# DLRM tower: per-group interaction pipeline with 32×32 Gram blocks, an SBUF slot buffer split between two engines, early context matmuls and merged id offsets

A Trainium2 kernel in raw Bass, reviewed for correctness before it was run.

## The reference

~~~python
import numpy as np
import jax
import jax.numpy as jnp
def _softmax(x, axis=-1):
    return jax.nn.softmax(x, axis=axis)
def _gelu(x):
    return jax.nn.gelu(x, approximate=True)
def _silu(x):
    return jax.nn.silu(x)
def _sigmoid(x):
    return jax.nn.sigmoid(x)
def _layernorm(x, axis=-1, eps=1e-05):
    m = jnp.mean(x, axis=axis, keepdims=True)
    v = jnp.var(x, axis=axis, keepdims=True)
    return (x - m) / jnp.sqrt(v + eps)
def _scatter_add(tgt, idx, src, axis=0):
    return tgt.at[idx].add(src)
def _segment_sum(src, seg, n):
    return jax.ops.segment_sum(src, seg, n)
kernel_name = 'mk_dlrm_tower_d1_rec_r8_1dcc26'
def setup_inputs(seed: int=0):
    np.random.seed(seed)
    _w = jnp.asarray
    def _rec_inputs():
        import jax
        import jax.numpy as jnp
        _tk = jax.random.key(seed)
        dense_ctx = jax.random.normal(jax.random.fold_in(_tk, 190), (512, 16), jnp.float32)
        ids = jnp.stack([jax.random.randint(jax.random.fold_in(_tk, 200 + f), (512,), 0, v, jnp.int32) for f, v in enumerate([12500, 1250, 12500, 1000, 12500, 1250, 1250, 1250, 1250, 12500, 12500, 1250, 1000, 1000, 1250, 1250, 12500, 12500, 1250, 1000, 12500, 1250, 1250, 1250, 1000, 1250, 1250, 1250, 1000, 1000, 1000, 1250])], axis=1)
        tbl_0 = 0.05 * jax.random.normal(jax.random.fold_in(_tk, 500 + 0), (12500, 256), jnp.float32)
        tbl_1 = 0.05 * jax.random.normal(jax.random.fold_in(_tk, 500 + 1), (1250, 256), jnp.float32)
        tbl_2 = 0.05 * jax.random.normal(jax.random.fold_in(_tk, 500 + 2), (12500, 256), jnp.float32)
        tbl_3 = 0.05 * jax.random.normal(jax.random.fold_in(_tk, 500 + 3), (1000, 256), jnp.float32)
        tbl_4 = 0.05 * jax.random.normal(jax.random.fold_in(_tk, 500 + 4), (12500, 256), jnp.float32)
        tbl_5 = 0.05 * jax.random.normal(jax.random.fold_in(_tk, 500 + 5), (1250, 256), jnp.float32)
        tbl_6 = 0.05 * jax.random.normal(jax.random.fold_in(_tk, 500 + 6), (1250, 256), jnp.float32)
        tbl_7 = 0.05 * jax.random.normal(jax.random.fold_in(_tk, 500 + 7), (1250, 256), jnp.float32)
        tbl_8 = 0.05 * jax.random.normal(jax.random.fold_in(_tk, 500 + 8), (1250, 256), jnp.float32)
        tbl_9 = 0.05 * jax.random.normal(jax.random.fold_in(_tk, 500 + 9), (12500, 256), jnp.float32)
        tbl_10 = 0.05 * jax.random.normal(jax.random.fold_in(_tk, 500 + 10), (12500, 256), jnp.float32)
        tbl_11 = 0.05 * jax.random.normal(jax.random.fold_in(_tk, 500 + 11), (1250, 256), jnp.float32)
        tbl_12 = 0.05 * jax.random.normal(jax.random.fold_in(_tk, 500 + 12), (1000, 256), jnp.float32)
        tbl_13 = 0.05 * jax.random.normal(jax.random.fold_in(_tk, 500 + 13), (1000, 256), jnp.float32)
        tbl_14 = 0.05 * jax.random.normal(jax.random.fold_in(_tk, 500 + 14), (1250, 256), jnp.float32)
        tbl_15 = 0.05 * jax.random.normal(jax.random.fold_in(_tk, 500 + 15), (1250, 256), jnp.float32)
        tbl_16 = 0.05 * jax.random.normal(jax.random.fold_in(_tk, 500 + 16), (12500, 256), jnp.float32)
        tbl_17 = 0.05 * jax.random.normal(jax.random.fold_in(_tk, 500 + 17), (12500, 256), jnp.float32)
        tbl_18 = 0.05 * jax.random.normal(jax.random.fold_in(_tk, 500 + 18), (1250, 256), jnp.float32)
        tbl_19 = 0.05 * jax.random.normal(jax.random.fold_in(_tk, 500 + 19), (1000, 256), jnp.float32)
        tbl_20 = 0.05 * jax.random.normal(jax.random.fold_in(_tk, 500 + 20), (12500, 256), jnp.float32)
        tbl_21 = 0.05 * jax.random.normal(jax.random.fold_in(_tk, 500 + 21), (1250, 256), jnp.float32)
        tbl_22 = 0.05 * jax.random.normal(jax.random.fold_in(_tk, 500 + 22), (1250, 256), jnp.float32)
        tbl_23 = 0.05 * jax.random.normal(jax.random.fold_in(_tk, 500 + 23), (1250, 256), jnp.float32)
        tbl_24 = 0.05 * jax.random.normal(jax.random.fold_in(_tk, 500 + 24), (1000, 256), jnp.float32)
        tbl_25 = 0.05 * jax.random.normal(jax.random.fold_in(_tk, 500 + 25), (1250, 256), jnp.float32)
        tbl_26 = 0.05 * jax.random.normal(jax.random.fold_in(_tk, 500 + 26), (1250, 256), jnp.float32)
        tbl_27 = 0.05 * jax.random.normal(jax.random.fold_in(_tk, 500 + 27), (1250, 256), jnp.float32)
        tbl_28 = 0.05 * jax.random.normal(jax.random.fold_in(_tk, 500 + 28), (1000, 256), jnp.float32)
        tbl_29 = 0.05 * jax.random.normal(jax.random.fold_in(_tk, 500 + 29), (1000, 256), jnp.float32)
        tbl_30 = 0.05 * jax.random.normal(jax.random.fold_in(_tk, 500 + 30), (1000, 256), jnp.float32)
        tbl_31 = 0.05 * jax.random.normal(jax.random.fold_in(_tk, 500 + 31), (1250, 256), jnp.float32)
        _rk = jax.random.fold_in(_tk, 7)
        W_top1 = 0.0441942 * jax.random.normal(jax.random.fold_in(_tk, 801), (512, 512), jnp.float32)
        W_top2 = 0.0441942 * jax.random.normal(jax.random.fold_in(_tk, 802), (512, 256), jnp.float32)
        W_top3 = 0.0625 * jax.random.normal(jax.random.fold_in(_tk, 803), (256, 1), jnp.float32)
        b_top1 = jnp.zeros((512,), jnp.float32)
        b_top2 = jnp.zeros((256,), jnp.float32)
        return (dense_ctx, ids, tbl_0, tbl_1, tbl_2, tbl_3, tbl_4, tbl_5, tbl_6, tbl_7, tbl_8, tbl_9, tbl_10, tbl_11, tbl_12, tbl_13, tbl_14, tbl_15, tbl_16, tbl_17, tbl_18, tbl_19, tbl_20, tbl_21, tbl_22, tbl_23, tbl_24, tbl_25, tbl_26, tbl_27, tbl_28, tbl_29, tbl_30, tbl_31, W_top1, b_top1, W_top2, b_top2, W_top3)
    dense_ctx, ids, tbl_0, tbl_1, tbl_2, tbl_3, tbl_4, tbl_5, tbl_6, tbl_7, tbl_8, tbl_9, tbl_10, tbl_11, tbl_12, tbl_13, tbl_14, tbl_15, tbl_16, tbl_17, tbl_18, tbl_19, tbl_20, tbl_21, tbl_22, tbl_23, tbl_24, tbl_25, tbl_26, tbl_27, tbl_28, tbl_29, tbl_30, tbl_31, W_top1, b_top1, W_top2, b_top2, W_top3 = _rec_inputs()
    def _L0_rec_setup():
        import jax, jax.numpy as jnp
        import numpy as np
        B, N, D = (1024, 32, 256)
        key = jax.random.key(seed)
        x = jax.random.normal(key, (B, N, D), dtype=jnp.float32)
        return {'x': x}
    _L0_rec_all = _L0_rec_setup()
    _L0_rec_in = {k: v for k, v in _L0_rec_all.items() if k in ()}
    del _L0_rec_all
    return {'dense_ctx': dense_ctx, 'ids': ids, 'tbl_0': tbl_0, 'tbl_1': tbl_1, 'tbl_2': tbl_2, 'tbl_3': tbl_3, 'tbl_4': tbl_4, 'tbl_5': tbl_5, 'tbl_6': tbl_6, 'tbl_7': tbl_7, 'tbl_8': tbl_8, 'tbl_9': tbl_9, 'tbl_10': tbl_10, 'tbl_11': tbl_11, 'tbl_12': tbl_12, 'tbl_13': tbl_13, 'tbl_14': tbl_14, 'tbl_15': tbl_15, 'tbl_16': tbl_16, 'tbl_17': tbl_17, 'tbl_18': tbl_18, 'tbl_19': tbl_19, 'tbl_20': tbl_20, 'tbl_21': tbl_21, 'tbl_22': tbl_22, 'tbl_23': tbl_23, 'tbl_24': tbl_24, 'tbl_25': tbl_25, 'tbl_26': tbl_26, 'tbl_27': tbl_27, 'tbl_28': tbl_28, 'tbl_29': tbl_29, 'tbl_30': tbl_30, 'tbl_31': tbl_31, 'W_top1': W_top1, 'b_top1': b_top1, 'W_top2': W_top2, 'b_top2': b_top2, 'W_top3': W_top3}
def reference(dense_ctx, ids, tbl_0, tbl_1, tbl_2, tbl_3, tbl_4, tbl_5, tbl_6, tbl_7, tbl_8, tbl_9, tbl_10, tbl_11, tbl_12, tbl_13, tbl_14, tbl_15, tbl_16, tbl_17, tbl_18, tbl_19, tbl_20, tbl_21, tbl_22, tbl_23, tbl_24, tbl_25, tbl_26, tbl_27, tbl_28, tbl_29, tbl_30, tbl_31, W_top1, b_top1, W_top2, b_top2, W_top3):
    import jax
    import jax.numpy as jnp
    def _L0_rec_ref(x):
        import jax, jax.numpy as jnp
        import numpy as np
        B, N, D = (1024, 32, 256)
        b, n, d = x.shape
        iu, ju = jnp.triu_indices(n, k=1)
        dots = jnp.einsum('bnd,bmd->bnm', x, x)
        return dots[:, iu, ju]
    e = jnp.stack([tbl_0[ids[:, 0]], tbl_1[ids[:, 1]], tbl_2[ids[:, 2]], tbl_3[ids[:, 3]], tbl_4[ids[:, 4]], tbl_5[ids[:, 5]], tbl_6[ids[:, 6]], tbl_7[ids[:, 7]], tbl_8[ids[:, 8]], tbl_9[ids[:, 9]], tbl_10[ids[:, 10]], tbl_11[ids[:, 11]], tbl_12[ids[:, 12]], tbl_13[ids[:, 13]], tbl_14[ids[:, 14]], tbl_15[ids[:, 15]], tbl_16[ids[:, 16]], tbl_17[ids[:, 17]], tbl_18[ids[:, 18]], tbl_19[ids[:, 19]], tbl_20[ids[:, 20]], tbl_21[ids[:, 21]], tbl_22[ids[:, 22]], tbl_23[ids[:, 23]], tbl_24[ids[:, 24]], tbl_25[ids[:, 25]], tbl_26[ids[:, 26]], tbl_27[ids[:, 27]], tbl_28[ids[:, 28]], tbl_29[ids[:, 29]], tbl_30[ids[:, 30]], tbl_31[ids[:, 31]]], axis=1)
    z = _L0_rec_ref(e)
    z = z.reshape(z.shape[0], -1)
    h = jnp.concatenate([z, dense_ctx], axis=1)
    h = jnp.maximum(h @ W_top1 + b_top1, 0.0)
    h = jnp.maximum(h @ W_top2 + b_top2, 0.0)
    y = h @ W_top3
    return y
_drawn_inputs = setup_inputs
def setup_inputs(seed=0):
    import zlib
    import numpy as np
    out = dict(_drawn_inputs(seed))
    spreads = {'b_top1': (0.0, 0.1), 'b_top2': (0.0, 0.1)}
    factors = {}
    for name, (base, spread) in spreads.items():
        noise = np.random.default_rng([zlib.crc32(name.encode()), seed]).standard_normal(out[name].shape)
        drawn = base * np.exp(spread * noise) if base else spread * noise
        out[name] = jnp.asarray(drawn.astype(out[name].dtype))
    for name, factor in factors.items():
        out[name] = (out[name] * factor).astype(out[name].dtype)
    return out
~~~

## The kernel before

This version passed the check below.

~~~python
from contextlib import ExitStack
import concourse.bass as bass
import numpy as np
from concourse import mybir
F32 = mybir.dt.float32
I32 = mybir.dt.int32
ALU = mybir.AluOpType
ACT = mybir.ActivationFunctionType
P = 128
B = 512
F = 32
D = 256
KD = D // P
CTX = 16
H1, H2 = 512, 256
KH1, KH2 = H1 // P, H2 // P
J = P // F
N = 128
NQ = B // N
G = N // J
PAIRS = G // 2
UNIT = 4
UNITS = PAIRS // UNIT
SLOTS = 16
XT_SLOTS = 4
S = F // 2
Q = 4
MM = S // Q
LANE = np.arange(F)[:, None]
SLOT = np.arange(S)[None, :]
TAKES_UPPER = np.where(LANE < S, LANE >= SLOT, LANE - S < SLOT)
def quarters(engine, quarter):
    quarter(0, True)
    with engine.Fori(0, NQ - 2) as turn:
        quarter(turn + 1, False)
    quarter(NQ - 1, False)
def dlrm_tower(nc, table, ids, base, eye, takes_upper, ctx_t, w1z, w1c, b1, w2, b2, w3, y):
    with ExitStack() as stack:
        def sbuf(name, shape, dt=F32):
            return stack.enter_context(nc.sbuf_tensor(name, shape, dt))
        def psum(name, shape):
            return stack.enter_context(nc.psum_tensor(name, shape, F32))
        def sem(name):
            return stack.enter_context(nc.semaphore(name))
        ids_sb = sbuf("ids_sb", [P, B // J], I32)
        base_sb = sbuf("base_sb", [P, B // J], I32)
        row_number = sbuf("row_number", [P, B // J], I32)
        rows = sbuf("rows", [P, SLOTS, D])
        identity = sbuf("identity", [P, P])
        upper_sb = sbuf("upper_sb", [P, S, 2 * UNIT], I32)
        xt = sbuf("xt", [P, XT_SLOTS, 2, KD, P])
        z = sbuf("z", [P, MM, N])
        ctx_sb = sbuf("ctx_sb", [CTX, B])
        w1z_sb = sbuf("w1z_sb", [P, MM, H1])
        w1c_sb = sbuf("w1c_sb", [CTX, H1])
        w2_sb = sbuf("w2_sb", [P, KH1, H2])
        w3_sb = sbuf("w3_sb", [P, KH2])
        b1_sb = sbuf("b1_sb", [P, KH1])
        b2_sb = sbuf("b2_sb", [P, KH2])
        h1_sb = sbuf("h1_sb", [P, KH1, N])
        h2_sb = sbuf("h2_sb", [P, KH2, N])
        y_sb = sbuf("y_sb", [1, B])
        xt_ps = [psum(f"xt_ps{i}", [P, 2, KD, P]) for i in range(2)]
        gram_ps = [psum(f"gram_ps{i}", [P, 2 * UNIT, P]) for i in range(2)]
        mlp_ps = [psum(f"mlp_ps{i}", [P, 4, N]) for i in range(2)]
        h1_ps = [mlp_ps[k % 2][:, k // 2, :] for k in range(KH1)]
        h2_ps = [mlp_ps[k % 2][:, 2, :] for k in range(KH2)]
        y_ps = mlp_ps[0][0:1, 3, :]
        ids_loaded = sem("ids_loaded")
        base_loaded = sem("base_loaded")
        identity_loaded = sem("identity_loaded")
        upper_loaded = sem("upper_loaded")
        ctx_loaded = sem("ctx_loaded")
        w1_loaded = sem("w1_loaded")
        b1_loaded = sem("b1_loaded")
        w2_loaded = sem("w2_loaded")
        b2_loaded = sem("b2_loaded")
        w3_loaded = sem("w3_loaded")
        numbered = sem("numbered")
        rows_landed = [sem(f"rows_landed{i}") for i in range(SLOTS)]
        rows_transposed = sem("rows_transposed")
        xt_ready = [sem("xt_even_ready"), sem("xt_odd_ready")]
        gram_ready = sem("gram_ready")
        z_lower_ready = sem("z_lower_ready")
        z_lower_seen = sem("z_lower_seen")
        z_ready = sem("z_ready")
        h1_done = sem("h1_done")
        h1_ready = sem("h1_ready")
        h2_done = sem("h2_done")
        h2_ready = sem("h2_ready")
        y_done = sem("y_done")
        y_ready = sem("y_ready")
        y_stored = sem("y_stored")
        block = stack.enter_context(nc.Block())
        @block.sync
        def _(sp):
            sp.dma_start(ids_sb[:], ids).then_inc(ids_loaded, 16)
            sp.dma_start(identity[:], eye).then_inc(identity_loaded, 16)
            sp.dma_start(upper_sb[:], takes_upper).then_inc(upper_loaded, 16)
            sp.dma_start(ctx_sb[:], ctx_t).then_inc(ctx_loaded, 16)
            sp.dma_start(w1c_sb[:], w1c).then_inc(ctx_loaded, 16)
            sp.dma_start(w1z_sb[:], w1z).then_inc(w1_loaded, 16)
            sp.dma_start(b1_sb[:], b1).then_inc(b1_loaded, 16)
            sp.dma_start(w2_sb[:], w2.rearrange("(k p) n -> p k n", p=P)).then_inc(w2_loaded, 16)
            sp.dma_start(b2_sb[:], b2).then_inc(b2_loaded, 16)
            sp.dma_start(w3_sb[:], w3).then_inc(w3_loaded, 16)
            sp.wait_ge(y_ready, NQ)
            sp.dma_start(y.rearrange("b o -> o b"), y_sb[:]).then_inc(y_stored, 16)
            sp.wait_ge(y_stored, 16)
        @block.gpsimd
        def _(pool):
            pool.wait_ge(numbered, 1)
            for n in range(B // J):
                if n >= SLOTS:
                    pool.wait_ge(rows_transposed, n + 1 - SLOTS)
                nc.gpsimd.indirect_dma_start(
                    rows[:, n % SLOTS, :], None, table,
                    bass.IndirectOffsetOnAxis(ap=row_number[:, n:n + 1], axis=0),
                ).then_inc(rows_landed[n % SLOTS], 16)
        def copy_xt(engine, copy, t, i, first):
            if not first or i >= XT_SLOTS:
                engine.wait_ge(gram_ready, t * PAIRS + (i + 1 - XT_SLOTS))
            engine.wait_ge(rows_transposed, t * G + 2 * (i + 1))
            copy(xt[:, i % XT_SLOTS], xt_ps[i % 2][:]).then_inc(xt_ready[i % 2], 1)
        def regroup_steps(u, j):
            to = z[:].rearrange("p m (g j) -> p m g j", j=J)
            dots = gram_ps[u % 2][F * j:F * j + F, :, F * j:F * j + F].rearrange("p g (c m q) -> p c m g q", c=2, q=Q)
            upper = upper_sb[F * j:F * j + F].rearrange("p (m q) g -> p m q g", q=Q)
            for q in range(Q):
                yield (to[F * q:F * q + F, :, 2 * UNIT * u:2 * UNIT * (u + 1), j], dots[:, 0, :, :, q],
                       dots[:, 1, :, :, q], upper[:, :, q, :])
        @block.vector
        def _(dve):
            def regroup_upper(t, u):
                dve.wait_ge(upper_loaded, 16)
                for j in range(J):
                    dve.wait_ge(z_lower_ready, t * (UNITS * J) + (u * J + j + 1)).then_inc(z_lower_seen, 1)
                    for z_to, _, upper_dots, upper in regroup_steps(u, j):
                        last = nc.vector.copy_predicated(z_to, upper, upper_dots)
                last.then_inc(z_ready, 1)
            def relu2(t):
                dve.wait_ge(b2_loaded, 16)
                for k in range(KH2):
                    dve.wait_ge(h2_done, t * KH2 + (k + 1))
                    nc.vector.tensor_scalar(h2_sb[:, k, :], h2_ps[k], b2_sb[:, k:k + 1], 0.0, ALU.add,
                                            ALU.max).then_inc(h2_ready, 1)
            def keep_y(t):
                dve.wait_ge(y_done, t + 1)
                nc.vector.tensor_copy(y_sb[0:1, bass.ds(t * N, N)], y_ps).then_inc(y_ready, 1)
            def quarter(t, first):
                for i in range(0, PAIRS, 2):
                    copy_xt(dve, nc.vector.tensor_copy, t, i, first)
                    if i == 0 and not first:
                        regroup_upper(t - 1, UNITS - 1)
                    if i and i % UNIT == 0:
                        regroup_upper(t, i // UNIT - 1)
                    if i == 4 and not first:
                        relu2(t - 1)
                    if i == 6 and not first:
                        keep_y(t - 1)
            dve.wait_ge(ids_loaded, 16)
            dve.wait_ge(base_loaded, 16)
            nc.vector.tensor_tensor(row_number[:], ids_sb[:], base_sb[:], ALU.add).then_inc(numbered, 1)
            quarters(nc.vector, quarter)
            regroup_upper(NQ - 1, UNITS - 1)
            relu2(NQ - 1)
            keep_y(NQ - 1)
        @block.scalar
        def _(act):
            def regroup_lower(t, u):
                act.wait_ge(gram_ready, t * PAIRS + UNIT * (u + 1))
                for j in range(J):
                    for z_to, lower_dots, _, _ in regroup_steps(u, j):
                        last = nc.scalar.copy(z_to, lower_dots)
                    last.then_inc(z_lower_ready, 1)
            def relu1(t):
                act.wait_ge(b1_loaded, 16)
                for k in range(KH1):
                    act.wait_ge(h1_done, t * KH1 + (k + 1))
                    nc.scalar.activation(h1_sb[:, k, :], h1_ps[k], ACT.Relu,
                                         bias=b1_sb[:, k:k + 1]).then_inc(h1_ready, 1)
            def quarter(t, first):
                if not first:
                    regroup_lower(t - 1, UNITS - 1)
                for i in range(1, PAIRS, 2):
                    copy_xt(act, nc.scalar.copy, t, i, first)
                    if i == 1 and not first:
                        relu1(t - 1)
                    if i % UNIT == 3 and i < PAIRS - 1:
                        regroup_lower(t, i // UNIT)
            act.dma_start(base_sb[:], base).then_inc(base_loaded, 16)
            quarters(nc.scalar, quarter)
            regroup_lower(NQ - 1, UNITS - 1)
            relu1(NQ - 1)
        @block.tensor
        def _(pe):
            def transposes(t, i, first):
                if not first or i >= 2:
                    pe.wait_ge(xt_ready[i % 2], t * (PAIRS // 2) + i // 2)
                for r in range(2):
                    g = 2 * i + r
                    pe.wait_ge(rows_landed[g % SLOTS], t * (G // SLOTS * 16) + (g // SLOTS + 1) * 16)
                    for k in range(KD):
                        last = nc.tensor.transpose(xt_ps[i % 2][:, r, k, :], rows[:, g % SLOTS, k * P:(k + 1) * P],
                                                   identity[:])
                    last.then_inc(rows_transposed, 1)
            def gram(t, i, first):
                u = i // UNIT
                pe.wait_ge(xt_ready[i % 2], t * (PAIRS // 2) + (i // 2 + 1))
                if i % UNIT == 0 and (u >= 2 or not first):
                    pe.wait_ge(z_ready, t * UNITS + (u - 1))
                for r in range(2):
                    for k in range(KD):
                        x = xt[:, i % XT_SLOTS, r, k, :]
                        last = nc.tensor.matmul(gram_ps[u % 2][:, 2 * (i % UNIT) + r, :], x, x, start=(k == 0),
                                                stop=(k == KD - 1))
                last.then_inc(gram_ready, 1)
            def layer1(t):
                pe.wait_ge(ctx_loaded, 32)
                pe.wait_ge(w1_loaded, 16)
                pe.wait_ge(z_ready, (t + 1) * UNITS)
                for n in range(KH1):
                    if n >= 2:
                        pe.wait_ge(h1_ready, t * KH1 + (n - 1))
                    for m in range(MM):
                        nc.tensor.matmul(h1_ps[n], w1z_sb[:, m, n * P:(n + 1) * P], z[:, m, :], start=(m == 0),
                                         stop=False)
                    nc.tensor.matmul(h1_ps[n], w1c_sb[:, n * P:(n + 1) * P], ctx_sb[:, bass.ds(t * N, N)],
                                     start=False, stop=True).then_inc(h1_done, 1)
            def layer2(t):
                pe.wait_ge(w2_loaded, 16)
                pe.wait_ge(h1_ready, t * KH1 + (KH1 - 1))
                for n in range(KH2):
                    for k in range(KH1):
                        if n == 0 and k == KH1 - 1:
                            pe.wait_ge(h1_ready, t * KH1 + KH1)
                        last = nc.tensor.matmul(h2_ps[n], w2_sb[:, k, n * P:(n + 1) * P], h1_sb[:, k, :],
                                                start=(k == 0), stop=(k == KH1 - 1))
                    last.then_inc(h2_done, 1)
            def layer3(t):
                pe.wait_ge(w3_loaded, 16)
                for k in range(KH2):
                    pe.wait_ge(h2_ready, t * KH2 + (k + 1))
                    last = nc.tensor.matmul(y_ps, w3_sb[:, k:k + 1], h2_sb[:, k, :], start=(k == 0),
                                            stop=(k == KH2 - 1))
                last.then_inc(y_done, 1)
            def quarter(t, first):
                for i in range(PAIRS):
                    transposes(t, i, first)
                    if i:
                        gram(t, i - 1, first)
                    elif not first:
                        gram(t - 1, PAIRS - 1, False)
                    if not first:
                        if i == 2:
                            layer1(t - 1)
                        if i == 3:
                            layer2(t - 1)
                        if i == 5:
                            layer3(t - 1)
            pe.wait_ge(identity_loaded, 16)
            quarters(nc.tensor, quarter)
            gram(NQ - 1, PAIRS - 1, False)
            layer1(NQ - 1)
            layer2(NQ - 1)
            layer3(NQ - 1)
def kernel(**inputs):
    import concourse.bacc as bacc
    from concourse.bass_utils import run_bass_kernel_spmd
    tables = [np.asarray(inputs[f"tbl_{f}"]) for f in range(F)]
    first_row = np.concatenate([[0], np.cumsum([t.shape[0] for t in tables])[:-1]]).astype(np.int32)
    w1 = np.asarray(inputs["W_top1"])
    pair_row = np.zeros((F, F), np.int64)
    pair_row[np.triu_indices(F, k=1)] = np.arange(F * (F - 1) // 2)
    w1z = np.zeros((P, MM, H1), w1.dtype)
    for lane in range(F):
        for slot in range(S):
            other = slot + S * int(TAKES_UPPER[lane, slot])
            if lane != other and not (lane >= S and other == lane - S):
                w1z[F * (slot % Q) + lane, slot // Q] = w1[pair_row[min(lane, other), max(lane, other)]]
    arrays = {
        "table": np.concatenate(tables),
        "ids": np.ascontiguousarray(np.asarray(inputs["ids"]).reshape(B // J, P).T),
        "base": np.repeat(np.tile(first_row, J)[:, None], B // J, axis=1),
        "eye": np.eye(P, dtype=np.float32),
        "takes_upper": np.repeat(np.tile(TAKES_UPPER.astype(np.int32), (J, 1))[:, :, None], 2 * UNIT, axis=2),
        "ctx_t": np.ascontiguousarray(np.asarray(inputs["dense_ctx"]).T),
        "w1z": w1z,
        "w1c": np.ascontiguousarray(w1[F * (F - 1) // 2:]),
        "b1": np.ascontiguousarray(np.asarray(inputs["b_top1"]).reshape(KH1, P).T),
        "w2": np.asarray(inputs["W_top2"]),
        "b2": np.ascontiguousarray(np.asarray(inputs["b_top2"]).reshape(KH2, P).T),
        "w3": np.ascontiguousarray(np.asarray(inputs["W_top3"]).reshape(KH2, P).T),
    }
    nc = bacc.Bacc("TRN2", target_bir_lowering=False, num_devices=1)
    drams = [nc.dram_tensor(f"in_{name}", a.shape, mybir.dt.from_np(a.dtype), kind="ExternalInput").ap()
             for name, a in arrays.items()]
    y = nc.dram_tensor("out_y", (B, 1), F32, kind="ExternalOutput").ap()
    dlrm_tower(nc, *drams, y)
    result = run_bass_kernel_spmd(nc, [{f"in_{name}": a for name, a in arrays.items()}], core_ids=[0])
    return result.results[0]["out_y"]
~~~

## The change

The interaction stage now works one four-sample group at a time. TensorE computes only the four 32×32 diagonal Gram blocks, each placed at its own 32-partition output, instead of a full 128×128 product. ScalarE and VectorE fold each eight-group unit into a compact `slots` buffer with two wide instructions, then share the scatter into `z`, two samples each. Layer 1 starts its context matmuls before `z` is complete, and the table offsets travel as one extra column of `ids`.

~~~diff
--- before.py
+++ after.py
@@ -17,13 +17,12 @@
 J = P // F
 N = 128
 NQ = B // N
 G = N // J
-PAIRS = G // 2
-UNIT = 4
-UNITS = PAIRS // UNIT
+UNIT = 8
+UNITS = G // UNIT
 SLOTS = 16
-XT_SLOTS = 4
+XT_SLOTS = 8
 S = F // 2
 Q = 4
 MM = S // Q
 LANE = np.arange(F)[:, None]
@@ -33,23 +32,23 @@
     quarter(0, True)
     with engine.Fori(0, NQ - 2) as turn:
         quarter(turn + 1, False)
     quarter(NQ - 1, False)
-def dlrm_tower(nc, table, ids, base, eye, takes_upper, ctx_t, w1z, w1c, b1, w2, b2, w3, y):
+def dlrm_tower(nc, table, ids, eye, takes_upper, ctx_t, w1z, w1c, b1, w2, b2, w3, y):
     with ExitStack() as stack:
         def sbuf(name, shape, dt=F32):
             return stack.enter_context(nc.sbuf_tensor(name, shape, dt))
         def psum(name, shape):
             return stack.enter_context(nc.psum_tensor(name, shape, F32))
         def sem(name):
             return stack.enter_context(nc.semaphore(name))
-        ids_sb = sbuf("ids_sb", [P, B // J], I32)
-        base_sb = sbuf("base_sb", [P, B // J], I32)
+        ids_sb = sbuf("ids_sb", [P, B // J + 1], I32)
         row_number = sbuf("row_number", [P, B // J], I32)
         rows = sbuf("rows", [P, SLOTS, D])
         identity = sbuf("identity", [P, P])
-        upper_sb = sbuf("upper_sb", [P, S, 2 * UNIT], I32)
-        xt = sbuf("xt", [P, XT_SLOTS, 2, KD, P])
+        upper_sb = sbuf("upper_sb", [P, UNIT, S], I32)
+        xt = sbuf("xt", [P, XT_SLOTS, KD, P])
+        slots = sbuf("slots", [P, 2, UNIT, S])
         z = sbuf("z", [P, MM, N])
         ctx_sb = sbuf("ctx_sb", [CTX, B])
         w1z_sb = sbuf("w1z_sb", [P, MM, H1])
         w1c_sb = sbuf("w1c_sb", [CTX, H1])
@@ -59,16 +58,15 @@
         b2_sb = sbuf("b2_sb", [P, KH2])
         h1_sb = sbuf("h1_sb", [P, KH1, N])
         h2_sb = sbuf("h2_sb", [P, KH2, N])
         y_sb = sbuf("y_sb", [1, B])
-        xt_ps = [psum(f"xt_ps{i}", [P, 2, KD, P]) for i in range(2)]
-        gram_ps = [psum(f"gram_ps{i}", [P, 2 * UNIT, P]) for i in range(2)]
+        xt_ps = [psum(f"xt_ps{i}", [P, 2 * KD, P])[:, 0:KD, :] for i in range(2)]
+        gram_ps = [psum(f"gram_ps{i}", [P, 2 * UNIT, F])[:, 0:UNIT, :] for i in range(2)]
         mlp_ps = [psum(f"mlp_ps{i}", [P, 4, N]) for i in range(2)]
         h1_ps = [mlp_ps[k % 2][:, k // 2, :] for k in range(KH1)]
         h2_ps = [mlp_ps[k % 2][:, 2, :] for k in range(KH2)]
         y_ps = mlp_ps[0][0:1, 3, :]
         ids_loaded = sem("ids_loaded")
-        base_loaded = sem("base_loaded")
         identity_loaded = sem("identity_loaded")
         upper_loaded = sem("upper_loaded")
         ctx_loaded = sem("ctx_loaded")
         w1_loaded = sem("w1_loaded")
@@ -80,11 +78,13 @@
         rows_landed = [sem(f"rows_landed{i}") for i in range(SLOTS)]
         rows_transposed = sem("rows_transposed")
         xt_ready = [sem("xt_even_ready"), sem("xt_odd_ready")]
         gram_ready = sem("gram_ready")
-        z_lower_ready = sem("z_lower_ready")
-        z_lower_seen = sem("z_lower_seen")
-        z_ready = sem("z_ready")
+        lower_ready = sem("lower_ready")
+        lower_seen = sem("lower_seen")
+        slots_ready = sem("slots_ready")
+        z_dve = sem("z_dve")
+        z_act = sem("z_act")
         h1_done = sem("h1_done")
         h1_ready = sem("h1_ready")
         h2_done = sem("h2_done")
         h2_ready = sem("h2_ready")
@@ -116,29 +116,27 @@
                 nc.gpsimd.indirect_dma_start(
                     rows[:, n % SLOTS, :], None, table,
                     bass.IndirectOffsetOnAxis(ap=row_number[:, n:n + 1], axis=0),
                 ).then_inc(rows_landed[n % SLOTS], 16)
-        def copy_xt(engine, copy, t, i, first):
-            if not first or i >= XT_SLOTS:
-                engine.wait_ge(gram_ready, t * PAIRS + (i + 1 - XT_SLOTS))
-            engine.wait_ge(rows_transposed, t * G + 2 * (i + 1))
-            copy(xt[:, i % XT_SLOTS], xt_ps[i % 2][:]).then_inc(xt_ready[i % 2], 1)
-        def regroup_steps(u, j):
+        def copy_xt(engine, copy, t, g, first):
+            if not first or g >= XT_SLOTS:
+                engine.wait_ge(gram_ready, t * G + (g + 1 - XT_SLOTS))
+            engine.wait_ge(rows_transposed, t * G + (g + 1))
+            copy(xt[:, g % XT_SLOTS], xt_ps[g % 2]).then_inc(xt_ready[g % 2], 1)
+        def spread(engine, copy, samples, done, t, u):
+            engine.wait_ge(slots_ready, t * UNITS + (u + 1))
             to = z[:].rearrange("p m (g j) -> p m g j", j=J)
-            dots = gram_ps[u % 2][F * j:F * j + F, :, F * j:F * j + F].rearrange("p g (c m q) -> p c m g q", c=2, q=Q)
-            upper = upper_sb[F * j:F * j + F].rearrange("p (m q) g -> p m q g", q=Q)
-            for q in range(Q):
-                yield (to[F * q:F * q + F, :, 2 * UNIT * u:2 * UNIT * (u + 1), j], dots[:, 0, :, :, q],
-                       dots[:, 1, :, :, q], upper[:, :, q, :])
+            for j in samples:
+                held = slots[F * j:F * j + F, u % 2].rearrange("p g (m q) -> p m g q", q=Q)
+                for q in range(Q):
+                    last = copy(to[F * q:F * q + F, :, UNIT * u:UNIT * (u + 1), j], held[:, :, :, q])
+            last.then_inc(done, 1)
         @block.vector
         def _(dve):
-            def regroup_upper(t, u):
+            def take_upper(t, u):
                 dve.wait_ge(upper_loaded, 16)
-                for j in range(J):
-                    dve.wait_ge(z_lower_ready, t * (UNITS * J) + (u * J + j + 1)).then_inc(z_lower_seen, 1)
-                    for z_to, _, upper_dots, upper in regroup_steps(u, j):
-                        last = nc.vector.copy_predicated(z_to, upper, upper_dots)
-                last.then_inc(z_ready, 1)
+                dve.wait_ge(lower_ready, t * UNITS + (u + 1)).then_inc(lower_seen, 1)
+                nc.vector.copy_predicated(slots[:, u % 2], upper_sb[:], gram_ps[u % 2][:, :, S:F]).then_inc(slots_ready, 1)
             def relu2(t):
                 dve.wait_ge(b2_loaded, 16)
                 for k in range(KH2):
                     dve.wait_ge(h2_done, t * KH2 + (k + 1))
@@ -147,87 +145,92 @@
             def keep_y(t):
                 dve.wait_ge(y_done, t + 1)
                 nc.vector.tensor_copy(y_sb[0:1, bass.ds(t * N, N)], y_ps).then_inc(y_ready, 1)
             def quarter(t, first):
-                for i in range(0, PAIRS, 2):
-                    copy_xt(dve, nc.vector.tensor_copy, t, i, first)
-                    if i == 0 and not first:
-                        regroup_upper(t - 1, UNITS - 1)
-                    if i and i % UNIT == 0:
-                        regroup_upper(t, i // UNIT - 1)
-                    if i == 4 and not first:
+                for g in range(0, G, 2):
+                    copy_xt(dve, nc.vector.tensor_copy, t, g, first)
+                    if g == 0 and not first:
+                        take_upper(t - 1, UNITS - 1)
+                        spread(dve, nc.vector.tensor_copy, (0, 1), z_dve, t - 1, UNITS - 1)
+                    if g == 4 and not first:
                         relu2(t - 1)
-                    if i == 6 and not first:
+                    if g == 8 and not first:
                         keep_y(t - 1)
+                    if g and g % UNIT == 0:
+                        take_upper(t, g // UNIT - 1)
+                        spread(dve, nc.vector.tensor_copy, (0, 1), z_dve, t, g // UNIT - 1)
             dve.wait_ge(ids_loaded, 16)
-            dve.wait_ge(base_loaded, 16)
-            nc.vector.tensor_tensor(row_number[:], ids_sb[:], base_sb[:], ALU.add).then_inc(numbered, 1)
+            nc.vector.tensor_tensor(row_number[:], ids_sb[:, 0:B // J],
+                                    ids_sb[:, B // J:B // J + 1].broadcast_to([P, B // J]), ALU.add).then_inc(numbered, 1)
             quarters(nc.vector, quarter)
-            regroup_upper(NQ - 1, UNITS - 1)
+            take_upper(NQ - 1, UNITS - 1)
+            spread(dve, nc.vector.tensor_copy, (0, 1), z_dve, NQ - 1, UNITS - 1)
             relu2(NQ - 1)
             keep_y(NQ - 1)
         @block.scalar
         def _(act):
-            def regroup_lower(t, u):
-                act.wait_ge(gram_ready, t * PAIRS + UNIT * (u + 1))
-                for j in range(J):
-                    for z_to, lower_dots, _, _ in regroup_steps(u, j):
-                        last = nc.scalar.copy(z_to, lower_dots)
-                    last.then_inc(z_lower_ready, 1)
+            def take_lower(t, u):
+                act.wait_ge(gram_ready, t * G + UNIT * (u + 1))
+                nc.scalar.copy(slots[:, u % 2], gram_ps[u % 2][:, :, 0:S]).then_inc(lower_ready, 1)
             def relu1(t):
                 act.wait_ge(b1_loaded, 16)
                 for k in range(KH1):
                     act.wait_ge(h1_done, t * KH1 + (k + 1))
                     nc.scalar.activation(h1_sb[:, k, :], h1_ps[k], ACT.Relu,
                                          bias=b1_sb[:, k:k + 1]).then_inc(h1_ready, 1)
             def quarter(t, first):
                 if not first:
-                    regroup_lower(t - 1, UNITS - 1)
-                for i in range(1, PAIRS, 2):
-                    copy_xt(act, nc.scalar.copy, t, i, first)
-                    if i == 1 and not first:
+                    take_lower(t - 1, UNITS - 1)
+                for g in range(1, G, 2):
+                    copy_xt(act, nc.scalar.copy, t, g, first)
+                    if g == 1 and not first:
+                        spread(act, nc.scalar.copy, (2, 3), z_act, t - 1, UNITS - 1)
+                    if g == 3 and not first:
                         relu1(t - 1)
-                    if i % UNIT == 3 and i < PAIRS - 1:
-                        regroup_lower(t, i // UNIT)
-            act.dma_start(base_sb[:], base).then_inc(base_loaded, 16)
+                    if g % UNIT == UNIT - 1 and g < G - 1:
+                        take_lower(t, g // UNIT)
+                    if g > UNIT and g % UNIT == 1:
+                        spread(act, nc.scalar.copy, (2, 3), z_act, t, g // UNIT - 1)
             quarters(nc.scalar, quarter)
-            regroup_lower(NQ - 1, UNITS - 1)
+            take_lower(NQ - 1, UNITS - 1)
+            spread(act, nc.scalar.copy, (2, 3), z_act, NQ - 1, UNITS - 1)
             relu1(NQ - 1)
         @block.tensor
         def _(pe):
-            def transposes(t, i, first):
-                if not first or i >= 2:
-                    pe.wait_ge(xt_ready[i % 2], t * (PAIRS // 2) + i // 2)
-                for r in range(2):
-                    g = 2 * i + r
-                    pe.wait_ge(rows_landed[g % SLOTS], t * (G // SLOTS * 16) + (g // SLOTS + 1) * 16)
+            def transposes(t, g, first):
+                if not first or g >= 2:
+                    pe.wait_ge(xt_ready[g % 2], t * (G // 2) + g // 2)
+                pe.wait_ge(rows_landed[g % SLOTS], t * (G // SLOTS * 16) + (g // SLOTS + 1) * 16)
+                for k in range(KD):
+                    last = nc.tensor.transpose(xt_ps[g % 2][:, k, :], rows[:, g % SLOTS, k * P:(k + 1) * P],
+                                               identity[:])
+                last.then_inc(rows_transposed, 1)
+            def gram(t, g, first):
+                u = g // UNIT
+                pe.wait_ge(xt_ready[g % 2], t * (G // 2) + (g // 2 + 1))
+                if g % UNIT == 0 and (u >= 2 or not first):
+                    pe.wait_ge(slots_ready, t * UNITS + (u - 1))
+                for j in range(J):
                     for k in range(KD):
-                        last = nc.tensor.transpose(xt_ps[i % 2][:, r, k, :], rows[:, g % SLOTS, k * P:(k + 1) * P],
-                                                   identity[:])
-                    last.then_inc(rows_transposed, 1)
-            def gram(t, i, first):
-                u = i // UNIT
-                pe.wait_ge(xt_ready[i % 2], t * (PAIRS // 2) + (i // 2 + 1))
-                if i % UNIT == 0 and (u >= 2 or not first):
-                    pe.wait_ge(z_ready, t * UNITS + (u - 1))
-                for r in range(2):
-                    for k in range(KD):
-                        x = xt[:, i % XT_SLOTS, r, k, :]
-                        last = nc.tensor.matmul(gram_ps[u % 2][:, 2 * (i % UNIT) + r, :], x, x, start=(k == 0),
+                        x = xt[:, g % XT_SLOTS, k, F * j:F * j + F]
+                        last = nc.tensor.matmul(gram_ps[u % 2][F * j:F * j + F, g % UNIT, :], x, x, start=(k == 0),
                                                 stop=(k == KD - 1))
                 last.then_inc(gram_ready, 1)
             def layer1(t):
                 pe.wait_ge(ctx_loaded, 32)
+                for n in range(KH1):
+                    nc.tensor.matmul(h1_ps[n], w1c_sb[:, n * P:(n + 1) * P], ctx_sb[:, bass.ds(t * N, N)],
+                                     start=(n < 2), stop=False, skip_group_check=True)
                 pe.wait_ge(w1_loaded, 16)
-                pe.wait_ge(z_ready, (t + 1) * UNITS)
+                pe.wait_ge(z_dve, (t + 1) * UNITS)
+                pe.wait_ge(z_act, (t + 1) * UNITS)
                 for n in range(KH1):
                     if n >= 2:
                         pe.wait_ge(h1_ready, t * KH1 + (n - 1))
                     for m in range(MM):
-                        nc.tensor.matmul(h1_ps[n], w1z_sb[:, m, n * P:(n + 1) * P], z[:, m, :], start=(m == 0),
-                                         stop=False)
-                    nc.tensor.matmul(h1_ps[n], w1c_sb[:, n * P:(n + 1) * P], ctx_sb[:, bass.ds(t * N, N)],
-                                     start=False, stop=True).then_inc(h1_done, 1)
+                        last = nc.tensor.matmul(h1_ps[n], w1z_sb[:, m, n * P:(n + 1) * P], z[:, m, :], start=False,
+                                                stop=(m == MM - 1), skip_group_check=True)
+                    last.then_inc(h1_done, 1)
             def layer2(t):
                 pe.wait_ge(w2_loaded, 16)
                 pe.wait_ge(h1_ready, t * KH1 + (KH1 - 1))
                 for n in range(KH2):
@@ -244,24 +247,24 @@
                     last = nc.tensor.matmul(y_ps, w3_sb[:, k:k + 1], h2_sb[:, k, :], start=(k == 0),
                                             stop=(k == KH2 - 1))
                 last.then_inc(y_done, 1)
             def quarter(t, first):
-                for i in range(PAIRS):
-                    transposes(t, i, first)
-                    if i:
-                        gram(t, i - 1, first)
+                for g in range(G):
+                    transposes(t, g, first)
+                    if g:
+                        gram(t, g - 1, first)
                     elif not first:
-                        gram(t - 1, PAIRS - 1, False)
+                        gram(t - 1, G - 1, False)
                     if not first:
-                        if i == 2:
+                        if g == 4:
                             layer1(t - 1)
-                        if i == 3:
+                        if g == 5:
                             layer2(t - 1)
-                        if i == 5:
+                        if g == 7:
                             layer3(t - 1)
             pe.wait_ge(identity_loaded, 16)
             quarters(nc.tensor, quarter)
-            gram(NQ - 1, PAIRS - 1, False)
+            gram(NQ - 1, G - 1, False)
             layer1(NQ - 1)
             layer2(NQ - 1)
             layer3(NQ - 1)
 def kernel(**inputs):
@@ -279,12 +282,11 @@
             if lane != other and not (lane >= S and other == lane - S):
                 w1z[F * (slot % Q) + lane, slot // Q] = w1[pair_row[min(lane, other), max(lane, other)]]
     arrays = {
         "table": np.concatenate(tables),
-        "ids": np.ascontiguousarray(np.asarray(inputs["ids"]).reshape(B // J, P).T),
-        "base": np.repeat(np.tile(first_row, J)[:, None], B // J, axis=1),
+        "ids": np.concatenate([np.asarray(inputs["ids"]).reshape(B // J, P).T, np.tile(first_row, J)[:, None]], axis=1),
         "eye": np.eye(P, dtype=np.float32),
-        "takes_upper": np.repeat(np.tile(TAKES_UPPER.astype(np.int32), (J, 1))[:, :, None], 2 * UNIT, axis=2),
+        "takes_upper": np.repeat(np.tile(TAKES_UPPER.astype(np.int32), (J, 1))[:, None, :], UNIT, axis=1),
         "ctx_t": np.ascontiguousarray(np.asarray(inputs["dense_ctx"]).T),
         "w1z": w1z,
         "w1c": np.ascontiguousarray(w1[F * (F - 1) // 2:]),
         "b1": np.ascontiguousarray(np.asarray(inputs["b_top1"]).reshape(KH1, P).T),
~~~

## The check

The check is the build for the chip, then a run in the instruction-level simulator with its race detector on. The run must end, and the outputs must be finite and agree with the reference within bounds. The ways it can end:

A. it passes
B. a data race: two accesses to the same memory (SBUF, PSUM or DRAM) that nothing orders, a PSUM bank conflict among them
C. a semaphore race: a wait that different increments can meet, or an increment or clear that is not ordered with a wait and can change what the wait sees
D. deadlock or hang: instructions wait on each other for ever, whether the build finds the cycle, the simulator stops, or the run times out
E. NaN or inf turns up in an output or on the way
F. wrong values: finite, but they differ from the reference by more than the check allows
G. a read of memory that was never written or still holds another tile's data, or an access out of bounds
H. the build refuses the kernel: no space, an operand or instruction that the hardware rules do not allow, or a check of the builder such as low-precision accumulation
I. the chip stops the program with an error

## The review, before the run

The constants are G=32 groups per quarter, UNIT=8, UNITS=4, XT_SLOTS=8 and quarters t=0..3.

**Column-tiled Gram (least trusted).** `gram_ps[u % 2][F * j:F * j + F, g % UNIT, :]` is a matmul output starting at partition 0, 32, 64 or 96, with K=128, M=32, fp32 and no explicit tile position. The Trainium skill's TensorE page allows column tiles at all four starts. Whether the builder derives the position itself, 96 included, is not visible in the code. Each group is start then stop back to back. A start clears only bits in its bank and quadrant, so finished columns keep their data.

**Gram banks.** The tensor `[P, 16, 32]` fp32 is 2 KiB, one bank. Reuse waits on `slots_ready, t * UNITS + (u - 1)`, so `take_upper(u-2)` is finished. That instruction itself waited on `lower_ready`, so both readers are done. At u=0, t≥1 the value 4t−1 names unit (t−1, 2), which is correct. ScalarE and VectorE never read one bank together.

**xt_ps and xt.** Each parity gains 16 increments per quarter, matching `t * (G // 2) + g // 2`. Reuse of an xt slot waits for gram g−8. Both are safe.

**slots.** ScalarE writes a half, VectorE overwrites it under the mask, and both engines read it after `slots_ready`. VectorE also waits on its own increment before it reads. `take_lower(u+2)` waits for gram 8u+23. PE reached that only after gram 8u+22 waited for VectorE's copy 8u+22, which follows `spread(t,u)` (issued at g=8u+8). The quarter boundaries hold too: (t,3) is spread at g=0, and its half is rewritten only after gram (t+1, 15). ScalarE's own reads stand ahead of its copy 8u+23, which gram 8u+23 waited for.

**z.** Layer 1 of t−1 runs at PE g=4. The first new write follows `take_lower(t,0)`, which needs gram 7, issued at PE g=8. Both `z_dve` and `z_act` are awaited at 4(t+1). Samples (0,1) and (2,3) occupy disjoint interleaved columns, and interleaved writes of this kind existed in the passing version.

**Early context matmuls.** These now precede the `z` waits, so the old ordering against `keep_y` is gone. It is replaced: `keep_y(t-1)` runs at VectorE g=8 of quarter t. PE's transpose 12 waits for VectorE's copy 10, which comes after it, and layer 1 of t comes later still. Earlier h1 and h2 reads are closed by layers 2 and 3.

**Written bits.** `start=(n < 2)` clears each mlp bank once. Groups n=2,3 find clear bits and overwrite; later `z` matmuls find set bits and add. This is the shared-bank idiom in the Trainium skill's PSUM page. `skip_group_check=True` covers the overlapping groups. ScalarE reads one mlp bank while PE writes the other: n=2 waits for h1_ready +1 and n=3 for +2.

**Deadlock.** At g=4, layer 1 needs spreads issued at VectorE g=0 and ScalarE g=1. `relu1` follows copy 3, `relu2` follows copy 4, and layer 3 at PE g=7 precedes transpose 8 and `keep_y`. Unit 0 closes as transpose 8, gram 7, `take_lower`, `take_upper`, then ScalarE's copy 9 and its spread. No cycle was found. The tail reaches `y_ready` = 4.

**Semaphores.** Each new one has a single incrementing engine and counts upward. `lower_seen` has no waiter.

**Layouts.** `held` maps slot = m·4+q to partition 32q+lane, matching `w1z[F * (slot % Q) + lane, slot // Q]`. `z` column 4g+j is the sample. The mask repeats along axis 1, matching `[P, UNIT, S]`. Every element of `slots` and `z` is written before it is read.

**Ids.** Shapes are [128,129] int32 with matching arguments; sums stay far below 2^24. The concatenated array may be column-major because `ascontiguousarray` is gone, which matters only to a runner that copies raw bytes. `broadcast_to` must exist on an access pattern.

**Numerics.** Only the fp32 summation order changes.

A 0.66, B 0.06, C 0.02, D 0.03, E 0.02, F 0.05, G 0.02, H 0.13, I 0.01

Forecast: A.

## The result

The version passed the check.

## Why

The pass agrees with a chain of orderings that can each be read from the code. No run with a part left out is shown, so every consequence of a slip named below is not run.

**Column-tiled Gram.** Each of the four outputs `gram_ps[u % 2][F * j:F * j + F, g % UNIT, :]` is 32 partitions by 32 columns. Its two matmuls run back to back with `start=(k == 0)` and `stop=(k == KD - 1)`. A start clears the written bits of the whole bank in that quadrant, but only finished columns lie there, and bits are cleared, not data. Leaving one group open in a quadrant while another started would have lost a partial sum. The build accepted the start partitions 0, 32, 64 and 96.

**Gram banks.** `psum(f"gram_ps{i}", [P, 2 * UNIT, F])` takes 16·32·4 = 2048 bytes, one full bank, though only `[:, 0:UNIT, :]` is used. At 1 KiB each, the two buffers could have shared a bank if the allocator packed them. PE would then write one while ScalarE or VectorE read the other. Reuse is held by `pe.wait_ge(slots_ready, t * UNITS + (u - 1))`. For (t, u) this is the count after unit 4t+u−2, the last user of the same bank. That `take_upper` had already waited for `lower_ready`, so both readers are finished.

**The `slots` halves.** `take_lower(t, u+2)` waits until gram 8u+23 is done. PE comes there only after gram 8u+22 has waited for VectorE's copy 8u+22, which stands behind the VectorE spread at g=8u+8. ScalarE's own spread of unit u stands ahead of its copy 8u+23, which gram 8u+23 has waited for. VectorE's overwrite in `take_upper(u+2)` waits for `lower_ready`, which ScalarE raises after its own spread of unit u.

**`z`.** Two engines now fill separate samples of it, so layer 1 waits twice: `pe.wait_ge(z_dve, (t + 1) * UNITS)` and `pe.wait_ge(z_act, (t + 1) * UNITS)`. With only the first, samples 2 and 3 of the last unit would be read without order in the tail, at `layer1(NQ - 1)`. At the calls inside `quarter`, gram 3 has already waited for ScalarE's copy 3, which stands behind that spread. The next quarter's writes need gram 7, which PE issues at g=8, after layer 1 at g=4.

**Early context matmuls.** With `start=(n < 2)`, n=0 and n=1 each clear one bank on all four quadrants. n=2 and n=3 then find clear bits in their own columns and overwrite. The `z` matmuls, with `start=False`, find set bits and add. Starting n=2 as well would clear the bits of n=0's columns, and the first `z` matmul of n=0 would overwrite its context part. `start=(m == 0)` left on the `z` matmuls would also drop it. Within layer 1, ScalarE's reads of the banks are held apart from the `z` matmuls by `pe.wait_ge(h1_ready, t * KH1 + (n - 1))`. The earlier `keep_y` stands ahead of VectorE copies that later transposes wait for through `xt_ready`.

**Progress.** Layer 1 at PE g=4 needs spreads at VectorE g=0 and ScalarE g=1. From PE those need gram 31 of the previous quarter, issued at PE g=0, and transposes 0 and 1. `relu1` stands behind copy 3 and `relu2` behind copy 4. Layer 3 at PE g=7 precedes transpose 8, which VectorE's copy 8 and then `keep_y` need.

**Ids.** The 129th column is added by `broadcast_to([P, B // J])`, and the outputs agree with the reference, so the array's memory order did no harm in this run.

The run does not settle which waits could be dropped. It also does not show what `lower_seen` is for, since nothing waits on it.

## On a chip

No run on a chip is shown. By the Trainium skill's PSUM page, on trn2 a start clears one bank on the quadrants it writes, and a later matmul overwrites where the bit is clear and adds where it is set, which is what the context matmuls rely on. For the column tiling of the fp32 Gram blocks and the memory order of `ids` under a hardware runner, this build and simulator pass are the only runs shown.

## The review in hindsight

The forecast was right. The deciding work was counting each reuse distance: the gram-bank wait as 4t−1 at u=0, the `slots` half through gram 8u+22, and `z` through gram 7 at PE g=8. The bit argument for `start=(n < 2)` closed the likeliest source of wrong values.

The main doubt, 0.13 on a build refusal, rested chiefly on whether the builder derives the column position, 96 included, and also on whether `broadcast_to` exists; the code alone could not close either, and the build did.

One sentence is loose: "so the old ordering against `keep_y` is gone. It is replaced". The chain through `xt_ready` already existed in the earlier version. There `keep_y(t - 1)` stood at VectorE i=6 of quarter t, ahead of the VectorE copies that PE waited for before the next layer 1. Nothing had to replace the removed order, and the conclusion is unaffected.

## What to carry to other kernels

When several accumulation groups are open at once in one PSUM bank and quadrant, check that only the first matmul issued there carries the start flag (or, on trn2, that the region was memset to 0 and no matmul carries it) and that the groups use disjoint columns. When one producer is split over two engines, check that the consumer is ordered after both engines at each place it runs, the tail included, and that reuse of each buffer half is ordered against both readers. When an instruction moves ahead of a wait, list what that wait ordered and find another line for each item.
